# A change to a kernel

A Trainium2 kernel in Tile. Each change is traced through the code before it is run; then its result is given, and at the end why.

## The inputs

From the reference program:

~~~python
kernel_name = 'mk_adj_preln_d2_adj_512_f85b59'
def setup_inputs(seed: int = 0):
    np.random.seed(seed)
    _w = jnp.asarray
    def _rec_inputs():
        import jax
        import jax.numpy as jnp
        _gk = jax.random.key(seed)
        x = -0.0003929 + 0.9999 * jax.random.normal(jax.random.fold_in(_gk, 1), (128, 128, 512), jnp.float32)
        _w = (1.0 + jnp.arange(128, dtype=jnp.float32)) ** -0.5
        _w = _w / _w.mean()
        _pij = jnp.clip(0.0625 * _w[:, None] * _w[None, :], 0.0, 1.0)
        _a = jax.random.uniform(jax.random.fold_in(_gk, 2), (128, 128)) < _pij
        _a = jnp.logical_or(_a, jnp.swapaxes(_a, -1, -2))
        _a = jnp.logical_or(_a, jnp.eye(128, dtype=bool))
        _af = _a.astype(jnp.float32)
        _af = _af * jax.random.uniform(jax.random.fold_in(_gk, 3), (128, 128), jnp.float32, 0.05, 1)
        adj = _af
        return x, adj
    x, adj = _rec_inputs()
    def _L0_gnn_setup():
        import jax, jax.numpy as jnp
        import numpy as np
        B, N, F_IN, F_OUT = (16, 2048, 512, 512)
        key = jax.random.key(seed)
        k1, k2, k3 = jax.random.split(key, 3)
        x = jax.random.normal(k1, (B, N, F_IN), dtype=jnp.float32)
        adj = jax.random.uniform(k2, (N, N), dtype=jnp.float32)
        bound = np.sqrt(6.0 / F_OUT)
        weight = jax.random.uniform(k3, (F_IN, F_OUT), dtype=jnp.float32, minval=-bound, maxval=bound)
        bias = jnp.zeros((F_OUT,), dtype=jnp.float32)
        return {'x': x, 'adj': adj, 'weight': weight, 'bias': bias}
    _L0_gnn_all = _L0_gnn_setup()
    _L0_gnn_in = {k: v for k, v in _L0_gnn_all.items() if k in ('weight', 'bias', )}
    del _L0_gnn_all
    def _L1_gnn_setup():
        import jax, jax.numpy as jnp
        import numpy as np
        B, N, D, H = (4, 2048, 512, 8)
        HD = D // H
        key = jax.random.key(seed)
        ks = jax.random.split(key, 10)
        x = jax.random.normal(ks[0], (B, N, D), dtype=jnp.float32)
        adj = (jax.random.uniform(ks[1], (N, N)) < 0.1).astype(jnp.float32)
        s = 1.0 / np.sqrt(D)
        Wq = jax.random.normal(ks[2], (D, D), dtype=jnp.float32) * s
        Wk = jax.random.normal(ks[3], (D, D), dtype=jnp.float32) * s
        Wv = jax.random.normal(ks[4], (D, D), dtype=jnp.float32) * s
        Wo = jax.random.normal(ks[5], (D, D), dtype=jnp.float32) * s
        bq = jnp.zeros((D,), jnp.float32)
        bk = jnp.zeros((D,), jnp.float32)
        bv = jnp.zeros((D,), jnp.float32)
        bo = jnp.zeros((D,), jnp.float32)
        return {'x': x, 'adj': adj, 'Wq': Wq, 'bq': bq, 'Wk': Wk, 'bk': bk, 'Wv': Wv, 'bv': bv, 'Wo': Wo, 'bo': bo}
    _L1_gnn_all = _L1_gnn_setup()
    _L1_gnn_in = {k: v for k, v in _L1_gnn_all.items() if k in ('Wq', 'bq', 'Wk', 'bk', 'Wv', 'bv', 'Wo', 'bo', )}
    del _L1_gnn_all
    return {
        "x": x,
        "adj": adj,
        "L0_gnn_weight": _L0_gnn_in["weight"],
        "L0_gnn_bias": _L0_gnn_in["bias"],
        "L1_gnn_Wq": _L1_gnn_in["Wq"],
        "L1_gnn_bq": _L1_gnn_in["bq"],
        "L1_gnn_Wk": _L1_gnn_in["Wk"],
        "L1_gnn_bk": _L1_gnn_in["bk"],
        "L1_gnn_Wv": _L1_gnn_in["Wv"],
        "L1_gnn_bv": _L1_gnn_in["bv"],
        "L1_gnn_Wo": _L1_gnn_in["Wo"],
        "L1_gnn_bo": _L1_gnn_in["bo"],
    }
~~~

## The kernel

This version passes the check below.

~~~python
from contextlib import ExitStack
import concourse.bass as bass
import concourse.tile as tile
from concourse import mybir
from concourse.masks import make_identity
from concourse._compat import with_exitstack
F32 = mybir.dt.float32
U16 = mybir.dt.uint16
BF16 = mybir.dt.bfloat16
AF = mybir.ActivationFunctionType
ALU = mybir.AluOpType
AX = mybir.AxisListType
EPS = 1e-5
NEG = 1e9
A11, A12, S1, A22, S2, S3, S4 = range(7)
W11, T1, W21, T2, W22, T3, T4 = range(7)
P1, P5, P2, P6, P3, P7, P4 = PRODUCTS = (
    (A11, W11),
    (S1, T1),
    (A12, W21),
    (S2, T2),
    (S4, W22),
    (S3, T3),
    (A22, T4),
)
LEFT_AT = {A11: 0, A12: 4, S1: 8, A22: 12, S2: 16, S3: 20, S4: 24}
LEFT_MORE = {A12: 28, A22: 31, S1: 34, S4: 37}
RIGHT_AT = {W11: 0, T1: 4, W21: 11, T2: 18, W22: 22, T3: 29, T4: 33}
SLOTS = 40
PARTS = ((0, 8), (8, 16), (16, 24), (24, 32), (32, 40))
def slot_of(left, k, n):
    if not left:
        return RIGHT_AT[k] + n
    return LEFT_AT[k] + n if n < 4 else LEFT_MORE[k] + n - 4
WINOGRAD_LEFT = ((4, 0, 1, True), (1, 1, 3, False), (5, 1, 0, True), (6, 2, 5, True))
WINOGRAD_RIGHT = ((4, 3, 1, True), (1, 1, 0, True), (5, 3, 1, True), (6, 2, 5, True))
PHASES = {
    False: (((2, 2, 0), (0, 0, 1), (1, 1, 2), (3, 6, 3)), ((6, 3, 2), (5, 5, 1)), ((4, 4, 1),)),
    True: (((2, 2, 0), (0, 0, 1), (3, 6, 2), (1, 1, 3)), ((6, 3, 3), (5, 5, 1)), ((4, 4, 1),)),
}
FIRST_LEFT = ((4, 0, 3, False), (5, 2, 3, True), (6, 1, 0, True), (2, 0, 2, False), (1, 1, 3, False))
FIRST_RIGHT = ((4, 0, 3, False), (5, 1, 3, True), (6, 2, 0, True), (1, 0, 1, False), (2, 2, 3, False))
SEVEN = ((3, 6, 0, 0), (0, 5, 0, 1), (2, 3, 0, 2), (1, 0, 0, 3), (4, 4, 1, 0), (5, 2, 1, 1), (6, 1, 1, 2))
def combine_one(engine, t, left, pair, step):
    def twice(n):
        x, y = (slot_of(left, k, n) for k in pair)
        return t[:, x : y + 1 : y - x, :]
    out, x, y, minus = step
    engine.tensor_tensor(twice(out), twice(x), twice(y), ALU.subtract if minus else ALU.add)
@with_exitstack
def kernel_body(
    ctx: ExitStack,
    tc: tile.TileContext,
    x: bass.AP,
    adj: bass.AP,
    w0: bass.AP,
    b0: bass.AP,
    wq: bass.AP,
    bq: bass.AP,
    wk: bass.AP,
    bk: bass.AP,
    wv: bass.AP,
    bv: bass.AP,
    wo: bass.AP,
    bo: bass.AP,
    out: bass.AP,
):
    nc = tc.nc
    B, N, D = x.shape
    P = 128
    H = 8
    HD = D // H
    NC = D // P
    GB = 4
    NG = B // GB
    SCALE = HD ** -0.5
    const = ctx.enter_context(tc.tile_pool(name="const", bufs=1))
    wp = ctx.enter_context(tc.tile_pool(name="wp", bufs=1))
    dp = ctx.enter_context(tc.tile_pool(name="dp", bufs=1, space=bass.MemoryType.DRAM))
    xp = ctx.enter_context(tc.tile_pool(name="xp", bufs=8))
    hp = ctx.enter_context(tc.tile_pool(name="hp", bufs=2))
    op = ctx.enter_context(tc.tile_pool(name="op", bufs=1))
    qp = ctx.enter_context(tc.tile_pool(name="qp", bufs=1))
    ap = ctx.enter_context(tc.tile_pool(name="ap", bufs=1))
    sp = ctx.enter_context(tc.tile_pool(name="sp", bufs=6))
    ps_c = ctx.enter_context(tc.tile_pool(name="ps_c", bufs=1, space=bass.MemoryType.PSUM))
    ps_t = ctx.enter_context(tc.tile_pool(name="ps_t", bufs=2, space=bass.MemoryType.PSUM))
    def halves(out, lhsT, rhs, **flags):
        for y in range(0, P, P // 2):
            nc.tensor.matmul(out[y : y + P // 2], lhsT[:, y : y + P // 2], rhs, **flags)
    def small_bank(name):
        return ps_t.tile([P, 512], F32, tag="bank", name=name)
    bank = {k: ps_c.tile([P, 512], F32, tag=f"bank_{k}", name=f"bank_{k}") for k in ("a0", "a1", "d0", "d1", "b", "c")}
    turn = [0]
    att_buf = [ap.tile([P, H, P], F32, tag=f"att{b}", name=f"att{b}") for b in range(GB + 1)]
    planes_dram = [dp.tile([P, 2, H * P], U16, tag=f"planes_{b}", name=f"planes_{b}") for b in range(GB)]
    h_dram = [dp.tile([P, 2, H * P], U16, tag=f"planes_h_{y}", name=f"planes_h_{y}") for y in range(2)]
    adj_sb, an = (att_buf[2][:, i, :] for i in range(2))
    bias_part = att_buf[4][:, 0:NC, :].rearrange("p c f -> p (c f)")
    ones = att_buf[4][:, NC, :]
    xts, staged = {}, {}
    def source(g, half):
        return staged.get((g, half)) if (g, half) in staged else xts[g, half]
    def load_x(g, halves=(0, 1), stage=False):
        for half in halves:
            if stage:
                slots = op_att.t[:, (LEFT_AT[A11], LEFT_AT[S2])[half] :][:, :8, :]
                t = staged[g, half] = slots.rearrange("p (j c) f -> p j (c f)", j=2)
            else:
                t = xts[g, half] = xp.tile([P, 2, D], F32, tag="xt", name=f"xt_{g}_{half}")
            b = g * GB + 2 * half
            nc.sync.dma_start(t, x[b : b + 2].rearrange("b n f -> n b f"))
    w_sb, w_dram = {}, {}
    w_buf = [wp.tile([P, SLOTS, P], F32, tag=f"w{i}", name=f"w{i}") for i in range(3)]
    class Weight:
        def __init__(self, t):
            self.t = t
        def blocks(self, k):
            return self.t[:, RIGHT_AT[k] : RIGHT_AT[k] + 4, :].rearrange("p (c r) f -> p c (r f)", c=2)
        def slot(self, k, n):
            return self.t[:, slot_of(False, k, n), :]
    def blocks_in_dram(w):
        return w.rearrange("(k c p) (o f) -> k o p c f", p=P, c=2, f=256)
    def load_w(name, w, t, parts=slice(0, 4)):
        w_sb[name] = Weight(t)
        for k, row, column in ((W11, 0, 0), (W21, 1, 0), (T1, 0, 1), (W22, 1, 1))[parts]:
            nc.sync.dma_start(w_sb[name].blocks(k), blocks_in_dram(w)[row, column])
    def keep_w(name):
        w_dram[name] = dp.tile([P, SLOTS, P], F32, tag=f"w_{name}", name=f"wd_{name}")
        nc.sync.dma_start(w_dram[name], w_sb[name].t)
    def load_b(name, b):
        t = const.tile([P, D], F32, name=f"b_{name}")
        nc.sync.dma_start(t, b.partition_broadcast(P))
        return t
    xts[0, 0] = xp.tile([P, 2, D], F32, tag="xt", name="xt_0_0")
    nc.sync.dma_start(adj_sb, adj)
    nc.sync.dma_start(xts[0, 0][:, 0, :], x[0])
    nc.sync.dma_start(xts[0, 0][:, 1, :], x[1])
    load_w("0", w0, w_buf[0], slice(0, 2))
    load_x(0, (1,))
    load_w("0", w0, w_buf[0], slice(2, 4))
    b0_bc = load_b("0", b0)
    load_x(1)
    load_w("q", wq, w_buf[1])
    bqk = const.tile([P, 2, NC], F32, name="bqk")
    with nc.allow_non_contiguous_dma(reason="two bias vectors, once"):
        nc.sync.dma_start(bqk[:, 0, :], bq.rearrange("(c p) -> p c", p=P))
        nc.sync.dma_start(bqk[:, 1, :], bk.rearrange("(c p) -> p c", p=P))
    load_w("k", wk, w_buf[2])
    bo_bc = load_b("o", bo)
    bv_c = const.tile([P, NC], F32, name="bv_c")
    with nc.allow_non_contiguous_dma(reason="one bias vector, once"):
        nc.sync.dma_start(bv_c, bv.rearrange("(c p) -> p c", p=P))
    load_x(2)
    ident = const.tile([P, P], F32, name="ident")
    ident16 = const.tile([P, P], BF16, name="ident16")
    mhalf = const.tile([P, 2], F32, name="mhalf")
    ant = const.tile([P, N], F32, name="ant")
    msk = const.tile([P, N], F32, name="msk")
    warm = const.tile([P, 1], F32, name="warm")
    def constants():
        nc.vector.memset(mhalf, -0.5)
        nc.vector.memset(ones, 1.0)
        nc.scalar.activation(warm, mhalf[:, 0:1], AF.Exp)
        make_identity(nc, ident)
        nc.gpsimd.tensor_copy(ident16, ident)
        deg = const.tile([P, 1], F32, name="deg")
        nc.vector.tensor_reduce(deg, adj_sb, AX.X, ALU.add)
        degc = const.tile([P, 1], F32, name="degc")
        nc.vector.tensor_scalar(degc, deg, 1.1754944e-38, None, ALU.max)
        dis = const.tile([P, 1], F32, name="dis")
        nc.gpsimd.tensor_tensor(dis, degc, mhalf[:, 0:1], ALU.pow)
        pos = const.tile([P, 1], F32, name="pos")
        nc.vector.tensor_scalar(pos, deg, 0.0, None, ALU.is_gt)
        disz = const.tile([P, 1], F32, name="disz")
        nc.vector.tensor_tensor(disz, dis, pos, ALU.mult)
        nc.vector.tensor_scalar(an, adj_sb, disz, None, ALU.mult)
        spin(7)
        pt_an = small_bank("pt_an")
        nc.tensor.transpose(pt_an[:, :N], an, ident)
        ln1(0, 0, (0,))
        nc.vector.tensor_scalar(ant, pt_an[:, :N], disz, None, ALU.mult)
        ln1(0, 0, (1,))
        nc.vector.tensor_scalar(msk, adj_sb, 1.0, NEG, ALU.subtract, ALU.mult)
        gcn_norm(0, 0)
        gcn_norm(0, 1)
    def combine_w(name, engine, steps=(0, 1, 2, 3)):
        t = w_sb[name].blocks
        for k in steps:
            out, x, y, f = (
                (T3, W22, T1, ALU.subtract),
                (T2, T3, W11, ALU.add),
                (T4, W21, T2, ALU.subtract),
                (T1, T1, W11, ALU.subtract),
            )[k]
            engine.tensor_tensor(t(out), t(x), t(y), f)
    INNER = [((T1, W22), step) for step in FIRST_RIGHT[:3]]
    INNER += [((W21, T4), WINOGRAD_RIGHT[0])]
    INNER += [((T1, W22), step) for step in FIRST_RIGHT[3:]]
    INNER += [((W21, T4), step) for step in WINOGRAD_RIGHT[1:]]
    def combine_inner(name, engine, steps=range(9)):
        for k in steps:
            pair, step = INNER[k]
            combine_one(engine, w_sb[name].t, False, pair, step)
    wo_rows = []
    def load_wo():
        for y in range(2):
            t = xp.tile([P, 2, D], F32, tag="xt", name=f"wo_{y}")
            nc.sync.dma_start(t, wo[y * 256 : (y + 1) * 256].rearrange("(c p) f -> p c f", p=P))
            wo_rows.extend((t[:, 0], t[:, 1]))
    def output_bias_part(c):
        part = bias_part
        if c == 0:
            nc.vector.tensor_scalar(part, wo_rows[0], bv_c[:, 0:1], None, ALU.mult)
        else:
            nc.vector.scalar_tensor_tensor(part, wo_rows[c], bv_c[:, c : c + 1], part, ALU.mult, ALU.add)
    def output_bias():
        pb = small_bank("pb")
        nc.tensor.matmul(pb, ones, bias_part, start=True, stop=True)
        nc.vector.tensor_tensor(bo_bc, pb, bo_bc, ALU.add)
    third = att_buf[3][:, 0:NC].rearrange("p c f -> p (c f)")
    class Norm:
        def __init__(self, src, name):
            self.src = src
            self.st = sp.tile([P, 2, 6], F32, tag="st", name=f"st_{name}")
            self.mv = sp.tile([P, 2, 2], F32, tag="mv", name=f"mv_{name}")
            self.ve = sp.tile([P, 2], F32, tag="ve", name=f"ve_{name}")
            self.rs = sp.tile([P, 2], F32, tag="rs", name=f"rs_{name}")
            self.nb = sp.tile([P, 2], F32, tag="nb", name=f"nb_{name}")
        def statistics(self, j):
            nc.vector.bn_stats(self.st[:, j, :], self.src[:, j, :])
            nc.vector.bn_aggr(self.mv[:, j, :], self.st[:, j, :])
        def scale(self, js):
            c = slice(js[0], js[-1] + 1)
            nc.gpsimd.tensor_scalar(self.ve[:, c], self.mv[:, c, 1], EPS, None, ALU.add)
            nc.gpsimd.tensor_tensor(self.rs[:, c], self.ve[:, c], mhalf[:, c], ALU.pow)
            for j in js:
                nc.gpsimd.tensor_scalar(
                    self.nb[:, j : j + 1], self.mv[:, j, 0:1], self.rs[:, j : j + 1], -1.0, ALU.mult, ALU.mult
                )
    def normalised(src, j, norm, name, start=False):
        rs, nb = norm.rs, norm.nb
        if start:
            h = third
        else:
            h = hp.tile([P, D], F32, tag="h", name=name)
        nc.scalar.activation(h, src[:, j, :], AF.Relu, bias=nb[:, j : j + 1], scale=rs[:, j : j + 1])
        return h
    def add_bias(t, bias, src=None, engine=nc.gpsimd):
        src = t if src is None else src
        engine.tensor_tensor(t, src, bias.unsqueeze(1).to_broadcast([P, t.shape[1], D]), ALU.add)
    class Operands:
        def __init__(self, name):
            self.t = op.tile([P, SLOTS, P], F32, tag=name, name=name)
        def blocks(self, i):
            return self.t[:, LEFT_AT[i] : LEFT_AT[i] + 4, :].rearrange("p (c j) n -> p c j n", c=2)
        def slot(self, i, n):
            return self.t[:, slot_of(True, i, n), :]
        def blocks_of(self, b):
            half, j = divmod(b, 2)
            first = LEFT_AT[S1 if half else A11]
            return self.t[:, first + j : first + 8 : 2, :]
        def combine(self, engine, inner=True, then=None, within=None):
            t, then, within = self.blocks, then or engine, within or engine
            engine.tensor_tensor(t(S3), t(A11), t(S1), ALU.subtract)
            engine.tensor_tensor(t(S1), t(S1), t(A22), ALU.add)
            then.tensor_tensor(t(S2), t(S1), t(A11), ALU.subtract)
            then.tensor_tensor(t(S4), t(A12), t(S2), ALU.subtract)
            if inner:
                for step in FIRST_LEFT:
                    combine_one(within, self.t, True, (S1, S4), step)
                for step in WINOGRAD_LEFT:
                    combine_one(within, self.t, True, (A12, A22), step)
    op_mix, op_norm, op_att = (Operands(f"op_{k}") for k in "aho")
    tail = []
    class Projection:
        def __init__(self, a, w, region, weights_stay, first=None, inner=True, whole=None):
            self.a, self.w, self.region, self.stay, self.first = a, w, region, weights_stay, first
            self.inner, self.whole = inner, whole if inner else None
        def matmul(self, out, left, right, start):
            lhsT, rhs = (right, left) if self.stay else (left, right)
            halves(out, lhsT, rhs, start=start, stop=True, skip_group_check=True)
        def product(self, out, product, fresh):
            i, k = product
            out = out.rearrange("p (r f) -> p r f", r=2)
            left, right = self.left.blocks(i), self.right.blocks(k)
            for c in range(2):
                for r in range(2):
                    start = fresh and c == 0 and r == 0
                    if self.stay:
                        self.matmul(out[:, r], left[:, c], right[:, c, r * P : (r + 1) * P], start)
                    else:
                        self.matmul(out[:, r], left[:, c, r, :], right[:, c, :], start)
        def seven(self, product, fresh, banks):
            i, k = product
            for x, y, b, place in (s for c in banks for s in SEVEN if s[2] == c):
                self.matmul(
                    bank[f"d{b}"][:, place * P : (place + 1) * P],
                    self.left.slot(i, x),
                    self.right.slot(k, y),
                    fresh and place == 0,
                )
        def phase(self, out, product, n):
            i, k = product
            for m, (x, y, place) in enumerate(PHASES[self.stay][n]):
                self.matmul(
                    out[:, place * P : (place + 1) * P],
                    self.left.slot(i, x),
                    self.right.slot(k, y),
                    n == 0 and m == 0,
                )
        def cut(self, half, y):
            t = self.region(half, y)
            return t.rearrange("p r (j f) -> p j r f" if self.stay else "p j (r f) -> p j r f", f=P)
        def add(self, dst, src, f=ALU.add):
            nc.vector.tensor_tensor(dst, dst, src, f)
        @staticmethod
        def two(d0, d1):
            return bass.AP(d0.tensor, d0.offset, [d0.ap[0], [d1.offset - d0.offset, 2], d0.ap[-1]])
        def diagonal(self, dst):
            return self.two(dst[:, 0, 0, :], dst[:, 1, 1, :])
        def across(self, dst):
            return self.two(*((dst[:, 1, 0, :], dst[:, 0, 1, :])[:: 1 if self.stay else -1]))
        def read(self, half, y, src):
            t = self.region(half, y)
            nc.vector.tensor_tensor(t, src.rearrange("p (r f) -> p r f", r=2), t, ALU.add)
        def read_first(self, half, y, src):
            if self.first is None:
                self.read(half, y, src)
            else:
                self.first(self.region(half, y), src.rearrange("p (r f) -> p r f", r=2), y)
        def seven_parts(self, half, y):
            dst = self.cut(half, y)
            diagonal = self.diagonal(dst)
            m = [bank[f"d{b}"].rearrange("p (s f) -> p s f", f=P) for b in range(2)]
            columns = m[0][:, 0:2].unsqueeze(2).to_broadcast([P, 2, 2, P])
            return dst, diagonal, m, columns
        def read_columns(self, half, y, first=False):
            dst, _, _, columns = self.seven_parts(half, y)
            if first and self.first is not None:
                self.first(dst.rearrange("p j r f -> p r j f"), columns, y)
            else:
                self.add(dst.rearrange("p j r f -> p r j f"), columns)
        def read_three(self, half, y, n):
            _, diagonal, m, _ = self.seven_parts(half, y)
            if n == 0:
                self.add(diagonal, m[1][:, 0:1].to_broadcast([P, 2, P]))
            else:
                self.add(diagonal, m[1][:, 1:3])
        def read_across(self, half, y, column):
            dst, _, m, _ = self.seven_parts(half, y)
            if not self.stay:
                if column == 0:
                    self.add(self.across(dst), m[0][:, 2:4])
            elif column == 0:
                self.add(dst[:, 1, 0], m[0][:, 3])
            else:
                self.add(dst[:, 0, 1], m[0][:, 2])
        def read_minus(self, half, y):
            _, diagonal, m, _ = self.seven_parts(half, y)
            self.add(diagonal, m[0][:, 2:4], ALU.subtract)
        def read_phase(self, half, y, src, n, part=(0, 1)):
            dst, m = self.cut(half, y), src.rearrange("p (s f) -> p s f", f=P)
            if n == 0:
                self.add(self.diagonal(dst), m[:, 1:4:2] if self.stay else m[:, 1:3])
            elif n == 1:
                if 0 in part:
                    self.add(self.across(dst), m[:, 2:4])
                if 1 in part:
                    self.add(dst[:, 0], m[:, 0:2])
            else:
                self.add(dst[:, 1], m[:, 1:2].to_broadcast([P, 2, P]))
        def read_others(self):
            self.read_across(0, 1, 0)
            self.read_minus(0, 1)
            self.read_across(0, 1, 1)
        def step(self, n):
            a, inner = bank[f"a{turn[0]}"], self.inner
            t, m = self.region(1, 0), bank["c"]
            left = tail.pop(0) if n in (1, 2) and tail else None
            if n == 0:
                self.left, self.right = self.a(), w_sb[self.w]
                self.product(a, P1, True)
                self.read_first(0, 0, a)
            elif n == 1:
                if inner:
                    self.seven(P5, True, (0,))
                else:
                    self.product(bank["d0"], P5, True)
                if left:
                    left[0]()
                if inner:
                    self.seven(P5, True, (1,))
            elif n == 2:
                if inner:
                    self.phase(bank["b"], P2, 0)
                else:
                    self.product(bank["b"], P2, True)
                if left:
                    left[0]()
            elif n == 3:
                self.product(a, P6, False)
                self.read_first(0, 1, a)
            elif n == 4:
                if inner:
                    self.phase(bank["b"], P2, 1)
                    if self.whole:
                        self.phase(m, P4, 0)
                    self.seven(P3, False, (1, 0))
                    self.read_phase(0, 0, bank["b"], 1, (0,))
                    if self.whole:
                        self.whole(t[:, 0, :], m[:, P : 3 * P], 0)
                        self.whole(t[:, 1, P:], m[:, 3 * P :], 1)
                        self.add(t[:, 0, :P], m[:, :P])
                else:
                    self.product(bank["d0"], P3, False)
            elif n == 5 and self.whole:
                self.phase(m, P4, 1)
                self.product(a, P7, False)
                self.whole(t[:, 1, :P], m[:, 3 * P :], 1)
                self.add(t[:, 1, :P], m[:, P : 2 * P])
                self.read_others()
                self.add(t[:, 0, :], a[:, : 2 * P])
                self.add(t[:, 1, P:], a[:, 3 * P :])
                turn[0] = 1 - turn[0]
            elif n == 5:
                self.product(a, P7, False)
                reads = [lambda: self.read_first(1, 0, a), lambda: self.read(1, 1, a)]
                for f in reads if self.stay else reads[::-1]:
                    f()
                turn[0] = 1 - turn[0]
            elif self.whole:
                self.phase(bank["b"], P2, 2)
                self.phase(m, P4, 2)
                self.read_phase(0, 0, bank["b"], 2)
                a = bank[f"a{1 - turn[0]}"]
                self.add(t[:, 1, :P], a[:, 2 * P : 3 * P])
                self.read(1, 1, a)
                self.read_phase(1, 0, m, 2)
            elif inner:
                self.phase(bank["b"], P2, 2)
                self.phase(bank["c"], P4, 0)
                self.read_phase(0, 0, bank["b"], 2)
                self.read_phase(1, 0, bank["c"], 0)
                for k in (1, 2):
                    tail.append(
                        (
                            lambda k=k: self.phase(bank["c"], P4, k),
                            lambda k=k: self.read_phase(1, 0, bank["c"], k),
                        )
                    )
            else:
                self.product(bank["c"], P4, True)
                self.read(1, 0, bank["c"])
            if n == 2:
                if inner:
                    self.read_phase(0, 0, bank["b"], 0)
                else:
                    self.read(0, 0, bank["b"])
            if left:
                left[1]()
        def rest(self, n):
            inner = self.inner
            if n == 1:
                if inner:
                    self.read_columns(1, 1, True)
                else:
                    self.read_first(1, 1, bank["d0"])
            elif n == 2 and inner:
                self.read_three(1, 1, 0)
                self.read_across(1, 1, 0)
                self.read_three(1, 1, 1)
                self.read_across(1, 1, 1)
                self.read_minus(1, 1)
            elif n == 4:
                if inner:
                    self.read_three(0, 1, 0)
                    self.read_phase(0, 0, bank["b"], 1, (1,))
                    self.read_three(0, 1, 1)
                    self.read_columns(0, 1)
                    if not self.whole:
                        self.read_others()
                else:
                    self.read(0, 1, bank["d0"])
        def steps(self):
            steps = [[lambda n=n: self.step(n), lambda n=n: self.rest(n)] for n in range(7)]
            return steps
    scale1, op_a, op_h, op_o = {}, {}, {}, {}
    hs = {}
    def ln1(g, half, js=(0, 1), ready=None):
        if (g, half) not in scale1:
            scale1[g, half] = Norm(source(g, half), f"1_{g}_{half}")
        for j in js:
            scale1[g, half].statistics(j)
        if ready is None or ready:
            scale1[g, half].scale(ready or js)
    def gcn_norm(g, b):
        half, j = divmod(b, 2)
        hs[g, b] = normalised(source(g, half), j, scale1[g, half], f"h_{g}_{b}", g == 1 and b == 2)
    def gcn_mix(g, b):
        if b == 0:
            op_a[g] = op_att if g == 1 else op_mix
        h = hs.pop((g, b))
        pa = small_bank(f"pa_{g}_{b}")
        for c in range(NC):
            halves(pa[:, c * P : (c + 1) * P], h[:, c * P : (c + 1) * P], ant, start=True, stop=True)
        src = pa.rearrange("p (c n) -> p c n", c=NC)
        if g == 1 and b < 2:
            nc.vector.tensor_copy(op_a[g].blocks_of(b), src)
        else:
            nc.scalar.copy(op_a[g].blocks_of(b), src)
    def gcn_operands(g):
        op_a[g].combine(nc.vector if g < 3 else nc.gpsimd, g > 1, within=nc.gpsimd)
    def gcn_residual(g, half, js=(0, 1)):
        if (g, half) in staged:
            t = xts[g, half] = xp.tile([P, 2, D], F32, tag="xt", name=f"xt_{g}_{half}")
            add_bias(t, b0_bc, staged[g, half])
        else:
            add_bias(xts[g, half][:, js[0] : js[-1] + 1, :], b0_bc)
    def residual_projection(g, a, w, inner):
        def region(half, y):
            return xts[g, half][:, :, y * 256 : (y + 1) * 256]
        return Projection(a, w, region, False, None, inner).steps()
    def gcn_weight(g):
        return residual_projection(g, lambda: op_a[g], "0", g > 1)
    def gcn_weight_plain(b):
        half, j = divmod(b, 2)
        w = w_sb["0"].blocks
        out = bank[("d0", "d1", "b", "c")[b]]
        for y, rows in enumerate(((w(W11), w(W21)), (w(T1), w(W22)))):
            for c in range(NC):
                block = ((A11, A12), (S1, A22))[half][c // 2]
                halves(
                    out[:, y * 256 : (y + 1) * 256],
                    op_a[0].slot(block, 2 * (c % 2) + j),
                    rows[c // 2][:, c % 2, :],
                    start=(c == 0),
                    stop=(c == NC - 1),
                )
        t = xts[0, half][:, j, :]
        nc.vector.tensor_tensor(t, out, t, ALU.add)
    def spin(n):
        for _ in range(n):
            nc.tensor.matmul(bank["a1"][:, :P], ones, ones, start=True, stop=True)
    scale2 = {}
    def ln2(g, half, js=(0, 1), ready=None):
        if (g, half) not in scale2:
            scale2[g, half] = Norm(xts[g, half], f"2_{g}_{half}")
        for j in js:
            scale2[g, half].statistics(j)
        if ready is None or ready:
            scale2[g, half].scale(ready or js)
    def norm_h(g, b):
        half, j = divmod(b, 2)
        hs[g, b] = normalised(xts[g, half], j, scale2[g, half], f"h2_{g}_{b}", g == 0 and b == 2)
    def transpose_h(g, b):
        if b == 0:
            op_h[g] = op_mix if g == NG - 1 else op_norm
        h2 = hs.pop((g, b))
        pt = small_bank(f"pt_{g}_{b}")
        planes = pt.bitcast(BF16).rearrange("p (z c n) -> p z c n", z=2, c=NC)
        words = h2.bitcast(BF16).rearrange("n (c f z) -> n z c f", c=NC, z=2)
        for z in range(2):
            for c in range(NC):
                for y in range(0, P, P // 2):
                    nc.tensor.transpose(planes[y : y + P // 2, z, c, :], words[:, z, c, y : y + P // 2], ident16)
        nc.scalar.copy(
            op_h[g].blocks_of(b).bitcast(U16).rearrange("p c (n z) -> p c n z", z=2),
            pt.bitcast(U16).rearrange("p (z c n) -> p c n z", z=2, c=NC),
        )
    def h_planes(g, half):
        t = qs[g - 1][:, 2 * half : 2 * half + 2, :].bitcast(U16)
        return t.rearrange("n c f -> n (c f)")
    def split_h(g, b):
        half, j = divmod(b, 2)
        h2 = hs.pop((g, b)).bitcast(U16).rearrange("n (c f z) -> n z c f", c=NC, z=2)
        planes = h_planes(g, half).rearrange("n (z c j f) -> n z c j f", z=2, c=NC, j=2)
        nc.scalar.copy(planes[:, :, :, j, :], h2)
    def write_h(g, half):
        nc.sync.dma_start(h_dram[half], h_planes(g, half).rearrange("n (z f) -> n z f", z=2))
    def turn_h(g, half):
        op_h[g] = op_norm
        first = LEFT_AT[S1 if half else A11]
        blocks = op_norm.t.bitcast(U16)[:, first : first + 8, :]
        nc.sync.dma_start_transpose(out=blocks, in_=h_dram[half].rearrange("n z f -> (n z) f"))
    def attention_operands(g):
        op_h[g].combine(nc.vector if g < 2 else nc.gpsimd, g > 0, within=nc.gpsimd)
    def attention_residual(g, half):
        add_bias(xts[g, half], bo_bc, engine=nc.gpsimd if g else nc.vector)
    qs, ks, vs = {}, {}, {}
    def qk(g, i):
        nm, store = (("q", qs), ("k", ks))[i]
        def region(half, y):
            if g not in store:
                store[g] = qp.tile([P, NC, GB * P], F32, tag=nm, name=f"{nm}_{g}")
            return store[g][:, 2 * y : 2 * y + 2, half * 256 : (half + 1) * 256]
        def first(dst, src, y):
            for r in range(2):
                oc = 2 * y + r
                nc.scalar.activation(dst[:, r], src[:, r], AF.Identity, bias=bqk[:, i, oc : oc + 1], scale=1.0)
        def part(dst, src, r):
            nc.scalar.activation(dst, src, AF.Identity, bias=bqk[:, i, r : r + 1], scale=1.0)
        return Projection(lambda: op_h[g], nm, region, True, first, g > 0, part if i == 1 else None).steps()
    def values(g):
        def region(half, y):
            if g not in vs:
                vs[g] = qp.tile([P, GB, D], F32, tag="v", name=f"v_{g}")
            return vs[g][:, 2 * half : 2 * half + 2, y * 256 : (y + 1) * 256]
        def first(dst, src, y):
            nc.scalar.copy(dst, src)
        return Projection(lambda: op_h[g], "v", region, False, first, g > 0).steps()
    maxima, sums = {}, {}
    def att_of(g, b):
        return att_buf[(b - g) % (GB + 1)]
    def turned_in_place(g, b):
        return g == NG - 1 or (g, b) in ((0, 2), (0, 3), (NG - 2, 3))
    def scores(g, b):
        cols = slice(b * P, (b + 1) * P)
        if b == 3:
            pair = [small_bank(f"pss_{g}_{b}_{p}") for p in range(2)]
        else:
            pair = [bank[k] for k in (("b", f"a{1 - turn[0]}") if b == 1 else ("d0", "d1"))]
        pss = [t.rearrange("q (c k) -> q c k", c=NC) for t in pair]
        for c in range(NC):
            for p in range(2):
                rows = slice(p * HD, (p + 1) * HD)
                nc.tensor.matmul(pss[p][:, c, :], qs[g][rows, c, cols], ks[g][rows, c, cols], start=True, stop=True)
        for p in range(2):
            dst = att_of(g, b)[:, p * NC : (p + 1) * NC, :]
            if masked_apart(g, b):
                nc.scalar.activation(dst, pss[p], AF.Copy, scale=SCALE)
            else:
                mask = msk.unsqueeze(1).to_broadcast([P, NC, P])
                nc.vector.scalar_tensor_tensor(dst, pss[p], SCALE, mask, ALU.mult, ALU.add)
    def masked_apart(g, b):
        return b == 3 and g < NG - 1
    def add_mask(g, b):
        att = att_of(g, b)
        nc.gpsimd.tensor_tensor(att, att, msk.unsqueeze(1).to_broadcast([P, H, P]), ALU.add)
    def row_max(g, b):
        nmx = maxima[g, b] = sp.tile([P, H], F32, tag="nmx", name=f"nmx_{g}_{b}")
        nc.vector.tensor_reduce(nmx, att_of(g, b), AX.X, ALU.max, negate=True)
    def exponentials(g, b, first, last):
        att, nmx = att_of(g, b), maxima[g, b]
        if first == 0:
            sums[g, b] = sp.tile([P, H], F32, tag="sm", name=f"sm_{g}_{b}")
        sm = sums[g, b]
        for h in range(first, last):
            nc.scalar.activation(
                att[:, h, :], att[:, h, :], AF.Exp, bias=nmx[:, h : h + 1], scale=1.0, accum_out=sm[:, h : h + 1]
            )
    def softmax_end(g, b):
        att = att_of(g, b)
        rsm = sp.tile([P, H], F32, tag="rsm", name=f"rsm_{g}_{b}")
        nc.vector.reciprocal(rsm, sums.pop((g, b)))
        if g == 1 or g == 0 and b >= 2:
            for h in range(H):
                nc.scalar.activation(att[:, h, :], att[:, h, :], AF.Identity, bias=0.0, scale=rsm[:, h : h + 1])
        else:
            nc.gpsimd.tensor_tensor(att, att, rsm.unsqueeze(2).to_broadcast([P, H, P]), ALU.mult)
    def split_att(g, b):
        halves = att_of(g, b).bitcast(U16).rearrange("q h (k z) -> q z (h k)", z=2)
        planes = att_of(g, b - 1).bitcast(U16).rearrange("q h k -> q (h k)").rearrange("q (z j) -> q z j", z=2)
        nc.scalar.copy(planes, halves)
        nc.sync.dma_start(planes_dram[b], planes)
    def turn_att(g, b):
        nc.sync.dma_start_transpose(out=att_of(g, b - 1).bitcast(U16), in_=planes_dram[b].rearrange("q z j -> (q z) j"))
    def transpose_att(g, b):
        att = att_of(g, b)
        for p in range(2):
            pt = small_bank(f"paT_{g}_{b}_{p}")
            for c in range(NC):
                nc.tensor.transpose(pt[:, c * P : (c + 1) * P], att[:, p * NC + c, :], ident)
            dst = att[:, p * NC : (p + 1) * NC, :].rearrange("k c q -> k (c q)")
            nc.scalar.copy(dst, pt)
    def attend(g, b):
        if g not in op_o:
            op_o[g] = op_norm if g == NG - 1 else op_att
        aT = att_of(g, b if turned_in_place(g, b) else b - 1)
        if b == 2 or b == 3:
            po = small_bank(f"po_{g}_{b}")
        else:
            po = bank["b" if b == 0 else f"a{1 - turn[0]}"]
        for c in range(NC):
            for p in range(2):
                h = 2 * c + p
                nc.tensor.matmul(
                    po[p * HD : (p + 1) * HD, c * P : (c + 1) * P],
                    vs[g][:, b, h * HD : (h + 1) * HD],
                    aT[:, p * NC + c, :],
                    start=True,
                    stop=True,
                )
        nc.scalar.copy(op_o[g].blocks_of(b), po.rearrange("p (c n) -> p c n", c=NC))
    def output_operands(g):
        op_o[g].combine(nc.vector if g == NG - 1 else nc.gpsimd, g < NG - 1, nc.gpsimd)
    def attention_out(g):
        inner = g < NG - 1
        return residual_projection(g, lambda: op_o[g], "o" if inner else "o last", inner)
    def store_half(g, half, cols=slice(0, D)):
        b = g * GB + 2 * half
        nc.sync.dma_start(out[b : b + 2].rearrange("b n f -> n b f")[:, :, cols], xts[g, half][:, :, cols])
    plan = {}
    def at(slot, place, f, *args):
        plan.setdefault((slot, place), []).append((f, *args))
    for t in range(-1, NG + 1):
        last = t == NG - 1
        if 0 <= t - 1 < NG - 1:
            g = t - 1
            for first, final, place, f, *args in (
                ("W1", "-Y6", "W5", turn_att, 0),
                ("W4b", "-Y6b", "W1b", split_att, 1),
                ("W5", "-Y3", "W2", exponentials, 2, 0, H // 2),
                ("W6", "-Y4", "W3", exponentials, 2, H // 2, H),
                ("Q2c", "-Y5b", "W4b", softmax_end, 2),
                ("Q1", "-Y5", "W5", exponentials, 3, 0, H // 2),
                ("Q2", "-Y6", "W6", exponentials, 3, H // 2, H),
                ("Q0", "Q1", "Q0", turn_att, 1),
                ("Q4b", "Q0b", "Q0b", softmax_end, 3),
                ("Q4b", "Q0b", "Q3b", split_att, 2),
                ("Q6b", "Q2", "Q5b", split_att, 3),
                ("K1", "Q2", "K0", turn_att, 2),
                ("K3", "Q5", "K2", turn_att, 3),
            ):
                place = first if t == 1 else final if last else place
                if f in (split_att, turn_att) and turned_in_place(g, args[0]):
                    continue
                at(t - place.startswith("-"), place.strip("-"), f, g, *args)
            if t == 1:
                at(1, "K3", transpose_att, g, 2)
                at(1, "K5", transpose_att, g, 3)
            elif last:
                at(t, "K1", transpose_att, g, 3)
            for b in (2, 3, 0, 1):
                at(t, "V0", attend, g, b)
        if t == 0:
            at(0, "Q0b", ln2, 1, 0)
            at(0, "Q1b", ln2, 1, 1)
            at(0, "K6", norm_h, 1, 0)
            at(0, "K6", norm_h, 1, 1)
            at(1, "W0", transpose_h, 1, 0)
            at(1, "W0", norm_h, 1, 2)
            at(1, "W1", transpose_h, 1, 1)
            at(1, "W1", norm_h, 1, 3)
            at(1, "W2", transpose_h, 1, 2)
            at(1, "W3", transpose_h, 1, 3)
            at(1, "W4b", attention_operands, 1)
            at(2, "Q5", attention_residual, 1, 0)
            at(2, "K1", attention_residual, 1, 1)
        elif 1 <= t + 1 < NG and t >= 0:
            g = t + 1
            at(t, "K0b" if g < NG - 1 else "Q0b", ln2, g, 0)
            at(t, "K6b" if g < NG - 1 else "Q3b", ln2, g, 1)
            if g == NG - 1:
                places = ("Q3", "Q4", "Q5", "Q5", "Q6", "Q6", "K1", "K2", "K2")
                steps = ((norm_h, 0), (norm_h, 1), (transpose_h, 0), (norm_h, 2), (transpose_h, 1), (norm_h, 3))
                steps += ((transpose_h, 2), (transpose_h, 3))
            else:
                places = ("K6", "K6", "V0b", "V1c", "V1c", "V2", None, None, "Y5")
                steps = ((norm_h, 0), (norm_h, 1), (norm_h, 2), (norm_h, 3), (split_h, 2), (split_h, 3))
                for half in range(2):
                    at(t, ("V1", "V2b")[half], write_h, g, half)
                    at(t, ("V5", "Y1b")[half], turn_h, g, half)
            for place, (f, b) in zip(places, steps):
                at(t, place, f, g, b)
            at(t, places[8], attention_operands, g)
            at(t + 1, "Q3", attention_residual, g, 0)
            at(t + 1, "Q4", attention_residual, g, 1)
        if 1 < t <= NG:
            at(t, "Y3" if t == NG else "Q3" if last else "W3", store_half, t - 2, 1)
        if 3 <= t + 2 < NG:
            at(t, "W0b" if t > 1 else "W0", load_x, t + 2, (0,), t > 1)
            at(t, "W1" if t > 1 else "W0", load_x, t + 2, (1,), t > 1)
        if 2 <= t + 2 < NG:
            g = t + 2
            if t > 0:
                at(t, "Q0b", ln1, g, 0, (0,), ())
                at(t, "Q1b", ln1, g, 0, (1,), (0, 1))
                at(t, "Q3b", ln1, g, 1)
            places = (("Q3", "Q5"), ("Q4", "Q6"), ("Q5b", "K1"), ("Q6", "K2"))
            for b, (norm, mix) in enumerate(places):
                at(t, norm, gcn_norm, g, b)
                at(t, mix, gcn_mix, g, b)
            at(t, "K2" if t > 0 else "V1b", gcn_operands, g)
            at(t, "Q6" if t > 1 else "Y1" if t > 0 else "K3", gcn_residual, g, 0)
            at(t, "K1" if t > 1 else "Y2" if t > 0 else "K3", gcn_residual, g, 1)
        if 0 <= t < NG:
            g = t
            for b in (0, 1, 3, 2):
                at(t, "V0", scores, g, b)
            if t > 0:
                at(t, "V0", output_operands, t - 1)
                for b in range(2 if t < NG - 2 else 0):
                    at(t, "V0", split_h, t + 1, b)
            at(t, "V1b", row_max, g, 0)
            at(t, "V3b", exponentials, g, 0, 0, H // 2)
            at(t, "V4b", exponentials, g, 0, H // 2, H)
            at(t, "V6", softmax_end, g, 0)
            if last:
                at(t, "V5b", row_max, g, 1)
                at(t, "V5b", exponentials, g, 1, 0, H // 2)
                at(t, "V6", exponentials, g, 1, H // 2, H)
                at(t, "Y1b", softmax_end, g, 1)
                at(t, "Y2", transpose_att, g, 0)
                at(t, "Y4", transpose_att, g, 1)
            else:
                if t > 0:
                    at(t, "V3b", row_max, g, 1)
                    at(t, "Y1", exponentials, g, 1, 0, H // 2)
                    at(t, "Y2", exponentials, g, 1, H // 2, H)
                    at(t, "Y4", softmax_end, g, 1)
                else:
                    at(t, "V4b", row_max, g, 1)
                    at(t, "V5b", exponentials, g, 1, 0, H // 2)
                    at(t, "V6", exponentials, g, 1, H // 2, H)
                    at(t + 1, "W1b", softmax_end, g, 1)
                at(*((t, "Y3b") if t > 0 else (1, "W1")), split_att, g, 0)
                at(t, "V6b", row_max, g, 2)
                at(*((t, "Y1") if t > 0 else (1, "W0")), add_mask, g, 3)
                at(*((t, "Y3b" if g == NG - 2 else "Y6b") if t > 0 else (1, "W6b")), row_max, g, 3)
        if last:
            g = t
            at(t, "Y0", row_max, g, 2)
            at(t + 1, "W0", combine_w, "o last", nc.gpsimd)
            at(t, "Y1", exponentials, g, 2, 0, H)
            at(t, "Y1b", row_max, g, 3)
            at(t, "Y2b", softmax_end, g, 2)
            at(t, "Y3", exponentials, g, 3, 0, H)
            at(t, "Y4b", softmax_end, g, 3)
            at(t, "Y6", transpose_att, g, 2)
            at(t + 1, "W0", transpose_att, g, 3)
            for b in range(GB):
                at(t + 1, "W0", attend, g, b)
            at(t + 1, "W0", output_operands, g)
            at(t + 1, "Y4", store_half, g, 0, slice(0, 256))
            at(t + 1, "Y5", store_half, g, 0, slice(256, 512))
            at(t + 1, "Y6", store_half, g, 1, slice(256, 512))
    uses, reading = [], [-1]
    for t in range(1, NG + 1):
        uses += ["0"] if t + 1 < NG else []
        uses += ["q", "v"] if t < NG else []
        uses += ["o" if t < NG else "o last"]
    def reload_w(n, part):
        if n >= len(uses):
            return
        name = uses[n]
        if name == "o last":
            if part == len(PARTS) - 1:
                load_w(name, wo, w_buf[n % 2])
            return
        if part == 0:
            w_sb[name] = Weight(w_buf[n % 2])
        some = slice(*PARTS[part])
        nc.sync.dma_start(w_sb[name].t[:, some, :], w_dram[name][:, some, :])
    def reloads_of(t):
        when = {
            "W": ((t, "W6"), (t, "Q1"), (t, "K3"), (t, "K3"), (t, "K3")),
            "Q": ((t, "K4"), (t, "K4"), (t, "K6"), (t, "V0"), (t, "V0")),
            "V": ((t, "V3"), (t, "Y0"), (t, "Y2"), (t, "Y2"), (t, "Y3")),
            "Y": ((t, "Y5"), (t + 1, "W0"), (t + 1, "W0"), (t + 1, "W0"), (t + 1, "W3" if t + 1 < NG - 1 else "Q5")),
        }
        if t == 1:
            when["Q"] = ((1, "K3"),) * len(PARTS)
        for kind in "WQVY":
            if kind == "W" and t + 1 == NG or kind in "QV" and t == NG:
                continue
            reading[0] += 1
            for part, place in enumerate(when[kind]):
                at(*place, reload_w, reading[0] + 2, part)
    def block(t, kind, g, dense_of):
        dense = dense_of(g) if 0 <= g < NG else None
        for n in range(7):
            for place, part in ((f"{kind}{n}", 0), (f"{kind}{n}b", 1), (f"{kind}{n}c", 2)):
                for f, *args in plan.get((t, place), ()):
                    f(*args)
                if dense is not None and part < len(dense[n]):
                    dense[n][part]()
    def prologue():
        constants()
        spin(6)
        gcn_mix(0, 0)
        gcn_mix(0, 1)
        ln1(0, 1)
        combine_w("0", nc.vector, (0, 1, 2))
        gcn_residual(0, 0, (0,))
        gcn_norm(0, 2)
        gcn_weight_plain(0)
        gcn_residual(0, 0, (1,))
        gcn_mix(0, 2)
        gcn_norm(0, 3)
        ln1(1, 0)
        ln1(1, 1)
        gcn_weight_plain(1)
        gcn_residual(0, 1)
        gcn_mix(0, 3)
        gcn_norm(1, 0)
        gcn_norm(1, 1)
        gcn_weight_plain(2)
        gcn_mix(1, 0)
        gcn_norm(1, 2)
        gcn_mix(1, 1)
        gcn_norm(1, 3)
        for b in (2, 3):
            gcn_mix(1, b)
        for half in range(2):
            gcn_residual(1, half)
        ln2(0, 0)
        gcn_operands(1)
        gcn_weight_plain(3)
        combine_w("0", nc.vector, (3,))
        ln2(0, 1)
        for n, product in enumerate(gcn_weight(1)):
            if n == 1:
                norm_h(0, 0)
                norm_h(0, 1)
            elif n == 2:
                transpose_h(0, 0)
                norm_h(0, 2)
            elif n == 3:
                transpose_h(0, 1)
                norm_h(0, 3)
                ln1(2, 0)
                combine_w("q", nc.gpsimd)
            elif n == 4:
                transpose_h(0, 2)
                ln1(2, 1)
            elif n == 5:
                transpose_h(0, 3)
                attention_operands(0)
            product[0]()
            product[1]()
        load_w("v", wv, op_att.t)
        load_wo()
        for n in range(4):
            at(0, f"Q{n}b", combine_w, "k", nc.vector, (n,))
            at(0, f"K{n}b", combine_w, "v", nc.vector, (n,))
            at(0, f"V{(1, 2, 3, 5)[n]}b", output_bias_part, n)
        at(0, "Q0", combine_inner, "0", nc.gpsimd)
        at(0, "Q2", keep_w, "0")
        at(0, "K0", combine_inner, "q", nc.gpsimd)
        at(0, "K2", keep_w, "q")
        at(0, "V1", combine_inner, "v", nc.gpsimd, range(4))
        at(0, "V5", combine_inner, "v", nc.gpsimd, (4, 5))
        at(1, "W0", combine_inner, "v", nc.gpsimd, (6, 7, 8))
        at(1, "W0", keep_w, "v")
        at(1, "W0", load_w, "o", wo, op_att.t)
        at(0, "V0", combine_inner, "k", nc.gpsimd)
        at(1, "Q3c", combine_w, "o", nc.gpsimd)
        at(1, "Q5", combine_inner, "o", nc.gpsimd)
        at(1, "K3", keep_w, "o")
        at(1, "W0", output_bias)
        at(1, "K1c", attention_residual, 0, 0)
        at(1, "K2c", attention_residual, 0, 1)
    with tc.manual_schedule(
        engines={
            mybir.EngineType.PE,
            mybir.EngineType.DVE,
            mybir.EngineType.Activation,
            mybir.EngineType.Pool,
            mybir.EngineType.SP,
        }
    ):
        prologue()
        for t in range(1, NG + 1):
            reloads_of(t)
        for t in range(NG + 1):
            if t > 0:
                block(t, "W", t + 1, gcn_weight)
            if t < NG:
                block(t, "Q", t, lambda g: qk(g, 0))
                block(t, "K", t, lambda g: qk(g, 1))
                block(t, "V", t, values)
            block(t, "Y", t - 1, attention_out)
            if 0 < t < NG:
                store_half(t - 1, 0)
            elif t == NG:
                store_half(t - 1, 1, slice(0, 256))
_INS = [
    "x",
    "adj",
    "L0_gnn_weight",
    "L0_gnn_bias",
    "L1_gnn_Wq",
    "L1_gnn_bq",
    "L1_gnn_Wk",
    "L1_gnn_bk",
    "L1_gnn_Wv",
    "L1_gnn_bv",
    "L1_gnn_Wo",
    "L1_gnn_bo",
]
_OUTS = [((128, 128, 512), "float32")]
def kernel(**inputs):
    import numpy as _np
    import concourse.bacc as _bacc
    import concourse.tile as _tile
    from concourse import mybir as _mybir
    from concourse.bass_utils import run_bass_kernel_spmd as _run
    nc = _bacc.Bacc("TRN2", target_bir_lowering=False, num_devices=1)
    arrays, args = {}, []
    for name in _INS:
        a = _np.ascontiguousarray(inputs[name])
        arrays[f"in_{name}_dram"] = a
        args.append(nc.dram_tensor(f"in_{name}_dram", a.shape, _mybir.dt.from_np(a.dtype), kind="ExternalInput").ap())
    for i, (shape, dtype) in enumerate(_OUTS):
        dt = _mybir.dt.from_np(_np.dtype(dtype))
        args.append(nc.dram_tensor(f"out_{i}_dram", shape, dt, kind="ExternalOutput").ap())
    with _tile.TileContext(nc) as tc:
        kernel_body(tc, *args)
    r = _run(nc, [arrays], core_ids=[0])
    got = tuple(r.results[0][f"out_{i}_dram"] for i in range(len(_OUTS)))
    return got[0]
~~~

## The check

Each version is built for the chip and then run in the instruction-level simulator with its race detector on. The run must end, and the outputs must be finite and agree with the reference within bounds. A version can fail by a data race, a semaphore race, a deadlock, NaN or inf, wrong values, a read of memory that it has not written, or a refusal by the build. The simulator fills memory that was never written with NaN and refuses most reads of bytes that still belong to an earlier tile. Tile gives a tile its slot at its first write; tiles of one tag take their slots in the order in which the code first writes them, while other ready work may be reordered; a deadlock over slots is found when the kernel is built.

## Change 1, to the kernel above

~~~diff
--- before.py
+++ after.py
@@ -709,14 +709,14 @@
             g = t - 1
             for first, final, place, f, *args in (
                 ("W1", "-Y6", "W5", turn_att, 0),
-                ("W4b", "-Y6b", "W1b", split_att, 1),
+                ("W6b", "-Y6b", "W1b", split_att, 1),
                 ("W5", "-Y3", "W2", exponentials, 2, 0, H // 2),
                 ("W6", "-Y4", "W3", exponentials, 2, H // 2, H),
-                ("Q2c", "-Y5b", "W4b", softmax_end, 2),
+                ("Q4c", "-Y5b", "W4b", softmax_end, 2),
                 ("Q1", "-Y5", "W5", exponentials, 3, 0, H // 2),
                 ("Q2", "-Y6", "W6", exponentials, 3, H // 2, H),
                 ("Q0", "Q1", "Q0", turn_att, 1),
-                ("Q4b", "Q0b", "Q0b", softmax_end, 3),
+                ("Q6c", "Q0b", "Q0b", softmax_end, 3),
                 ("Q4b", "Q0b", "Q3b", split_att, 2),
                 ("Q6b", "Q2", "Q5b", split_att, 3),
                 ("K1", "Q2", "K0", turn_att, 2),
@@ -738,13 +738,13 @@
             at(0, "Q1b", ln2, 1, 1)
             at(0, "K6", norm_h, 1, 0)
             at(0, "K6", norm_h, 1, 1)
-            at(1, "W0", transpose_h, 1, 0)
-            at(1, "W0", norm_h, 1, 2)
-            at(1, "W1", transpose_h, 1, 1)
-            at(1, "W1", norm_h, 1, 3)
-            at(1, "W2", transpose_h, 1, 2)
-            at(1, "W3", transpose_h, 1, 3)
-            at(1, "W4b", attention_operands, 1)
+            at(0, "V4", transpose_h, 1, 0)
+            at(0, "V4", norm_h, 1, 2)
+            at(0, "V5", transpose_h, 1, 1)
+            at(0, "V5", norm_h, 1, 3)
+            at(1, "W0", transpose_h, 1, 2)
+            at(1, "W1", transpose_h, 1, 3)
+            at(1, "W2b", attention_operands, 1)
             at(2, "Q5", attention_residual, 1, 0)
             at(2, "K1", attention_residual, 1, 1)
         elif 1 <= t + 1 < NG and t >= 0:
@@ -811,10 +811,10 @@
                     at(t, "Y4", softmax_end, g, 1)
                 else:
                     at(t, "V4b", row_max, g, 1)
-                    at(t, "V5b", exponentials, g, 1, 0, H // 2)
-                    at(t, "V6", exponentials, g, 1, H // 2, H)
-                    at(t + 1, "W1b", softmax_end, g, 1)
-                at(*((t, "Y3b") if t > 0 else (1, "W1")), split_att, g, 0)
+                    at(t + 1, "W2", exponentials, g, 1, 0, H // 2)
+                    at(t + 1, "W3", exponentials, g, 1, H // 2, H)
+                    at(t + 1, "W4c", softmax_end, g, 1)
+                at(*((t, "Y3b") if t > 0 else (1, "W1c")), split_att, g, 0)
                 at(t, "V6b", row_max, g, 2)
                 at(*((t, "Y1") if t > 0 else (1, "W0")), add_mask, g, 3)
                 at(*((t, "Y3b" if g == NG - 2 else "Y6b") if t > 0 else (1, "W6b")), row_max, g, 3)
@@ -948,7 +948,7 @@
         at(1, "Q3c", combine_w, "o", nc.gpsimd)
         at(1, "Q5", combine_inner, "o", nc.gpsimd)
         at(1, "K3", keep_w, "o")
-        at(1, "W0", output_bias)
+        at(1, "W0c", output_bias)
         at(1, "K1c", attention_residual, 0, 0)
         at(1, "K2c", attention_residual, 0, 1)
     with tc.manual_schedule(
~~~

### Trace

**Step 1. The diff, hunk by hunk.**
- Hunk 1: for `t == 1`, `split_att(0,1)` goes from W4b to W6b, `softmax_end(0,2)` from Q2c to Q4c, `softmax_end(0,3)` from Q4b to Q6c. Touches `att_buf`, `planes_dram[1]`, `sums`.
- Hunk 2: `transpose_h(1,0)`, `norm_h(1,2)` go to V4 of t=0; `transpose_h(1,1)`, `norm_h(1,3)` to V5; `transpose_h(1,2)` and `(1,3)` to W0 and W1 of t=1; `attention_operands(1)` to W2b. Touches `op_norm`, tag "h", tag "bank".
- Hunk 3: for g=0, b=1, exponentials go to W2 and W3 of t=1 and `softmax_end` to W4c; `split_att(0,0)` goes from W1 to W1c. Touches `att_buf[1]`, `att_buf[0]`, `att_buf[4]`, `planes_dram[0]`.
- Hunk 4: `output_bias` goes from W0 to W0c. Touches `ones`, `bias_part` (in `att_buf[4]`), `bo_bc`, a small bank.

**Step 2. How places become program order.** `block` walks `(f"{kind}{n}", 0), (f"{kind}{n}b", 1), (f"{kind}{n}c", 2)`; for each it calls the planned functions and then `dense[n][part]()`. Dense lists have two entries, so the c place comes after both dense parts of the same n and before the plain place of n+1. Instructions are traced in this order, and since the blocks sit under `tc.manual_schedule` for five engines, each engine issues its own in this order.

**Step 3. Hunk 2: does V4 overwrite operands that `values(0)` still reads?** `op_h[0]` and `op_h[1]` are both `op_norm`. `values(0)` has `inner` False, so step n runs: 0 P1 (A11), 1 P5 (S1), 2 P2 (A12), 3 P6 (S2), 4 P3 (S4), 5 P7 (S3), 6 P4 (A22). `blocks_of(0)` is `self.t[:, first + j : first + 8 : 2, :]` with first 0, j 0: slots 0, 2, 4, 6, in A11 and A12. Those were read at V0 and V2, before V4. `blocks_of(1)` at V5 takes slots 1, 3, 5, 7, equally past. `blocks_of(2)` and `(3)` begin at `LEFT_AT[S1]` = 8, slots 8 to 15 (S1, A22); A22's last read is V6 of t=0, and the writes come at W0 and W1 of t=1. With `inner` False nothing goes to `tail`. The placement respects the reads.

**Step 4. Hunk 2: tag "h" with bufs=2.** `norm_h(1,0)` and `norm_h(1,1)` take two slots at K6. At V4 `transpose_h(1,0)` is planned before `norm_h(1,2)`, and at V5 `transpose_h(1,1)` before `norm_h(1,3)`, so each new tile follows its predecessor's last reader. `norm_h` uses `third` only for `g == 0 and b == 2`. The `gcn_norm(2, b)` tiles are consumed by K2. No cycle over these slots is visible. The small banks rotate in code order, each transpose followed by its `nc.scalar.copy`.

**Step 5. Hunk 2: `attention_operands(1)` at W2b.** All four transposes are traced by W1. Its outputs S1 to S4, slots 5 and 13 (in A12 and A22) and the LEFT_MORE slots have no readers left from t=0, and `qk(1, 0)` starts at Q0. Closed.

**Step 6. Hunk 4: `output_bias` at W0c against `att_buf[4]`.** It reads `ones` and `bias_part`, both in `att_buf[4]`. The next planned writes of that buffer must follow W0c; the candidates are `split_att(0,0)` at W1c, and `turn_att(0,0)`. `bo_bc` is wanted at K1c by `attention_residual(0, 0)`. The order holds, provided those writers come at W1 or later, which the next step sets out.

**Step 7. Hunk 3: who writes `planes_dram[0]` before it is read?** The reader is `turn_att`: `nc.sync.dma_start_transpose(out=att_of(g, b - 1).bitcast(U16), in_=planes_dram[b]...)`. Its table row is `("W1", "-Y6", "W5", turn_att, 0)`. For t = 1, g = 0 the place is `first`, "W1"; there is no leading minus, so the call is `at(1, "W1", turn_att, 0, 0)`. Is it skipped? `turned_in_place(0, 0)` tests g == NG-1 = 31, or membership in ((0,2), (0,3), (30,3)); it is False, so the turn stays.

The writer is `split_att(0,0)`: `nc.scalar.copy(planes, halves)` then `nc.sync.dma_start(planes_dram[b], planes)`. Before the change it was put at (1, "W1") during iteration t = 0 of the planning loop, ahead of the turn, which is appended in iteration t = 1; one list, split first. After the change it is at (1, "W1c"), while the turn remains at (1, "W1"). By Step 2, W1 runs before W1c.

So `turn_att(0,0)` is issued before any write of `planes_dram[0]`. No other function writes that tile: `planes_dram[b]` appears only in `split_att` and `turn_att`, and no earlier split with b = 0 exists, since g = 0 is the first. This is a first read of a DRAM tile with no writer at all. Since dependencies follow traced order, no semaphore can make the read wait for a later write.

**Step 8. What follows from it.** The turn's destination is `att_of(0,-1)`, which is `att_buf[(-1) % 5]` = `att_buf[4]`. The later split then overwrites that buffer with the untransposed half-word planes, and `attend(0,0)` at V0 of t = 1 uses `att_of(g, b - 1)` = `att_buf[4]` as `aT`. Even if the empty read were tolerated, the first group's attention for b = 0 would use planes instead of the transposed weights. That damage lies behind the unwritten read.

**Step 9. The remaining moves of hunks 1 and 3.** For b = 1: exponentials at W2 and W3, `softmax_end` at W4c, `split_att` at W6b, `turn_att(0,1)` at Q0. The split writes planes into `att_buf[0]`, whose weights `split_att(0,0)` has read at W1c. This order is right: split precedes turn. For b = 2: exponentials W5, W6, `softmax_end` Q4c, `transpose_att` K3. For b = 3: exponentials Q1, Q2, `softmax_end` Q6c, `transpose_att` K5. `sums` entries are created at each `first == 0` call before they are popped. The "sm" and "nmx" tags have six slots for at most four live batches. Nothing else breaks.

**Step 10. Weighing.** The slots, banks and other orders hold; one pair is inverted. The turn at W1 reads `planes_dram[0]` before its split at W1c, on every schedule, since both DMAs are traced in that order on SP. Wrong values or NaN would come only after that read. The forecast is a failure by reading a DRAM tile that was never written, found by the build or at the DMA transpose in the simulator.

Verdict before the run: it reads memory that it has not written, or goes out of bounds (chance of passing: 3 in 100).

### Result

The version read memory that it had not written, or went out of bounds.

~~~text
RuntimeError: Attempt to read data for DRAM tensor planes_0_98 accessed memory that's uninitialized
~~~

## Trying a fix

Step 7 already found it. The message's planes_0_98 is the DRAM tile named planes_0, that is planes_dram[0]; turn_att(0,0) at W1 reads it while its first writer, split_att(0,0), now waits for W1c. A repair must trace the turn after W1c and before V0; moving the turn to W2 keeps every moved line.

~~~diff
--- before.py
+++ after.py
@@ -709,5 +709,5 @@
             g = t - 1
             for first, final, place, f, *args in (
-                ("W1", "-Y6", "W5", turn_att, 0),
+                ("W2", "-Y6", "W5", turn_att, 0),
                 ("W6b", "-Y6b", "W1b", split_att, 1),
                 ("W5", "-Y3", "W2", exponentials, 2, 0, H // 2),
~~~

At t = 1 the split at W1c now precedes the turn at W2, so planes_dram[0] is written before it is read, and att_buf[4] ends with the transposed weights before attend(0,0) at V0. output_bias at W0c has read that buffer already. The b = 1 split at W6b still precedes its turn at Q0. No tile or slot is added. The remaining risk is a fault in the other moves that the first error hid; none shows in their order. Chance of passing: 91 in 100.

The patched version passed the check.

The run confirms that tracing the turn at W2, after the split at W1c, removes the unwritten read, and that the other moves hold together with it; no hunk was tested alone, and the patched version was not run on a chip. The patch cures the fault and keeps all of the change's moves. The try's sentence that a repair must trace the turn after W1c is too strict. It is enough that the split is traced before its turn: a turn planned at W1c would be appended behind the split, and putting the split back at W1 would restore the order too, but would undo that move. It gives up the turn's place at W1, and the printed rows show no other split behind its turn.

## Why change 1 failed

A read depends only on writes traced before it, so the split has to be traced ahead of its turn; the rule comes from the code, and the runs bear it out. Before the change both calls shared one list, appended in planning trips t = 0 and t = 1, which alone kept their order. A chip would be harmed too (not run): the turn would bring in stale DRAM, and the later `nc.scalar.copy(planes, halves)` would leave untransposed half-words for `attend(0,0)`.

The trace in hindsight. The forecast was right, and by the real cause; Step 7 decided it. The recount agrees: slots 0, 2, 4, 6 and 1, 3, 5, 7 for b = 0 and 1, slots 8 to 15 for the second half, and NG = 32. Step 10 left open whether the build or the simulator would object; the message is a failed read of uninitialized data. Step 8's second damage shares the cause and is absent from the patched version, since its turn overwrites the planes after the split.

To carry over. When a planned call is moved to a later place within a block, look up every partner that reads its DRAM tile and compare the two places, suffix included; two calls that shared one place were ordered only by which was appended first.
